# A change to a kernel

A Trainium2 kernel in raw Bass. Each change is traced through the code before it is run; then its result is given, and at the end why.

## The inputs

From the reference program:

~~~python
kernel_name = 'mk_seq_postln_d1_jaxref_r8_310f0e'
~~~

The reference program's inputs, by name, type and shape:

~~~text
L0_attn_x: float32 [16, 512, 128]
L0_attn_Wq: float32 [128, 128]
L0_attn_Wk: float32 [128, 128]
L0_attn_Wv: float32 [128, 128]
L0_attn_Wo: float32 [128, 128]
L0_attn_G1: float32 [128, 8]
L0_attn_G2: float32 [8, 128]
L0_attn_gamma: float32 [128]
L0_attn_beta: float32 [128]
L0_attn_theta: float32 [16, 1, 8]
L0_ffn_router_w: float32 [8, 128]
L0_ffn_rg: float32 [8, 128, 512]
L0_ffn_ru: float32 [8, 128, 512]
L0_ffn_rd: float32 [8, 512, 128]
L0_ffn_sg: float32 [128, 1024]
L0_ffn_su: float32 [128, 1024]
L0_ffn_sd: float32 [1024, 128]
~~~

## The kernel

This version passes the check below. Parts that the changes do not touch are left out, as marked.

~~~python
import concourse.bass as bass
from concourse import mybir
from contextlib import ExitStack
f32 = mybir.dt.float32
f32r = mybir.dt.float32r
bf16 = mybir.dt.bfloat16
i32 = mybir.dt.int32
u32 = mybir.dt.uint32
ALU = mybir.AluOpType
ACT = mybir.ActivationFunctionType
AX = mybir.AxisListType
P = 128
D = 128
B, S = 16, 512
NC = S // P
T = 64
NS = S // T - 1
# ... lines 18 to 26 left out
NB = 6
DIRECT = 10
# ... lines 29 to 36 left out
def build(nc, x, wqk, wvg, g1t, g2, wo, gamma, beta, theta, rwt, rg, ru, rd, sg, su, sd, out):
# ... lines 38 to 40 left out
    with ctx:
        def sb(name, shape, dt=f32):
            return ctx.enter_context(nc.sbuf_tensor(name, shape, dt))
        def sem(name):
            return ctx.enter_context(nc.semaphore(name))
# ... lines 46 to 50 left out
        causal = sb("causal", [P, T])
        before = sb("before", [P, P], bf16)
# ... lines 53 to 87 left out
        VP = sb("VP", [P, 2, 2, NC, 256])
        VN = q_space[:, 4 * S:6 * S].rearrange("p (b c n) -> p b c n", b=2, c=NC)
        VS = q_space[:, 6 * S:8 * S].rearrange("p (c n) -> p c n", c=NC)
        EM = sb("EM", [P, 2, 2, 8, T])
        SM = sb("SM", [P, NS, 128])
        steps = SM[:].rearrange("p k n -> p (k n)")
        shift_by, turns, sines = (steps[:, 2 * PARTS * i:2 * PARTS * (i + 1)].rearrange("p (i a) -> p i a", i=2) for i in range(3))
        angle = steps[:, 6 * PARTS:7 * PARTS]
# ... lines 96 to 129 left out
        def flat_of(t):
            axes = "abcdef"[:len(t.shape) - 1]
# ... lines 132 to 142 left out
        ye = flat(VP)[:, 0:2 * CT * D].rearrange("p (e j d) -> p e j d", e=2, j=CT)
# ... lines 144 to 165 left out
        AV2 = EB2[:, :, 4 * T:8 * T]
# ... lines 167 to 172 left out
        pe_vg = sem("vg_projected")
        pe_kt = sem("k_by_token")
        pe_E = sem("energies")
        pe_S = sem("state_summed")
        pe_av = sem("attention_out")
        pe_sm = sem("crossed_states_read")
        pe_wo = sem("wo_projected")
        pe_x1T = sem("x1_transposed")
        pe_lg = sem("logits")
        pe_gt = sem("shared_gate")
        pe_up = sem("shared_up")
        pe_dn = sem("shared_down")
        a_hh = sem("hidden_hi"); v_hl = sem("hidden_lo"); a_dT = sem("down_copied"); pe_dT = sem("down_turned_back")
# ... lines 186 to 192 stand in the diff
        v_x1 = sem("x1_ready"); v_lg = sem("logits_copied"); v_rt = sem("route_steps"); v_M = sem("choices_ready")
        v_gap = sem("gap_ready"); v_slot = sem("slots_ready"); v_pos = sem("positions_read")
        v_e0 = sem("first_expert_noted"); v_tok = sem("tokens_noted")
        v_M2 = sem("mean_square_steps"); v_P = sem("slot_steps")
        g_c1 = sem("shift1"); g_c2 = sem("shift2"); a_nm = sem("gated_normed"); g_xb = sem("x_beta"); g_r1 = sem("rstd1"); g_r2 = sem("rstd2")
        g_fill = sem("dispatch_table_filled"); g_sc = (sem("rows_dispatched_even"), sem("rows_dispatched_odd"))
        g_q0 = (sem("first_q_by_head_first"), sem("first_q_by_head_second")); g_qm = (sem("q_by_head_first"), sem("q_by_head_second"))
        sp_x1 = sem("sums_stored"); xs_free = sem("sums_kept")
        e_ld = sem("expert_weights_loaded"); e_ldx = sem("expert_rows_loaded"); e_xT = sem("e_transposed"); e_gt = sem("e_gate"); e_gu = sem("e_up"); e_dn = sem("e_down")
        e_hi = sem("e_xhi"); e_lo = sem("e_xlo"); e_silu = sem("e_silu"); e_h = sem("e_hidden"); e_y = sem("e_copied")
        e_w = sem("e_weights_split"); s_ld = sem("shared_loaded"); sd_ld = sem("shared_down_loaded_again"); s_w = sem("shared_split")
        e_ix = sem("e_goal_steps"); e_goal = sem("e_goals")
        e_sc = (sem("e_scattered_even"), sem("e_scattered_odd"))
# ... lines 206 to 210 left out
        def need(eng, s, value):
            if value > 0:
                eng.wait_ge(s, value)
# ... lines 214 to 220 left out
        def shared_turn(b):
            if 2 <= b < DIRECT + 2:
                return b - 2
            return None
        def spare_turn(b, k):
            return 2 * (b - DIRECT - 2) + k
# ... lines 227 to 230 left out
        def q_by_head(eng, par, g2, h, loaded):
            rows = slice(16 * h, 16 * h + 16)
            eng.dma_start(QM[rows, g2, h % 2].rearrange("p t c n -> p (t c n)"),
                          QT[rows, par, g2].rearrange("p t n -> p (t n)")).then_inc(loaded, 16)
# ... lines 235 to 240 left out
            return sf[:, (8 * q + 7) % SF]
        def gates_before(b, c):
            q = shared_turn(b)
            if q is not None:
                return 8 * q + (0, 1, 3, 6)[c]
            if not no_ffn(b):
                return 0
            return 8 * SPARE + spare_turn(b, 0) + ((0, 0, 1, 2) if b == DIRECT + 2 else (1, 2, 2, 2) if b == B - 1 else (1, 1, 2, 2))[c]
        def masks_before_spare(b, k):
            if b == DIRECT + 2:
                return 8 * b + (3, 5)[k]
            return 8 * b + ((-1, 1) if b == B - 1 else (-1, 3))[k]
        def normed_by_act(b):
# ... lines 254 to 267 stand in the diff
            return w.rearrange("p (h d t) -> p h t d", t=2, d=HD)
        def projected_once(f):
            return within(f, 3, DIRECT + 2)
        def no_ffn(b):
            return DIRECT + 2 <= b < B
        def input_bank(n):
            return (UB if n == 1 else PB[0])[:]
        def position_bank(b):
            if no_ffn(b):
                return (UB[:] if b < B - 1 else PB[1])[:, 0:8 * NC]
            return SBK[:, P:P + 8 * NC]
        def stage2(eng, step):
            for e in range(E):
# ... lines 281 to 286 left out
        SPARE, RELOADED, AGAIN = DIRECT, DIRECT + 1, DIRECT + 2
        def rows_stored(b):
            return sum(16 if k < DIRECT + 4 else 32 for k in range(DIRECT + 2, b + 1) if k != B)
# ... lines 290 to 294 left out
        FIRST_JOB = [sum(len(x) for x in JOBS[:g]) for g in range(LATE + 1)]
# ... lines 296 to 298 left out
        def _(sp):
# ... lines 300 to 303 left out
            for dst, src in [(g1t_s, g1t), (g2_s, g2), (wvg_s[:, 0:D], wvg)]:
                sp.dma_start(dst, src).then_inc(ld_g, 16)
            for dst, src in [(bet[:], beta.rearrange("(o d) -> o d", o=1).broadcast_to([P, D])), (wo_s[:], wo), (rwt_s[:], rwt),
                             (gam[:], gamma.rearrange("(o d) -> o d", o=1).broadcast_to([P, D]))]:
                sp.dma_start(dst, src).then_inc(ld_w, 16)
            sp.wait_ge(ld_x, 16)
            sp.dma_start(xin[:, 1], x_v[1]).then_inc(ld_x, 16)
            sp.dma_start(sraw[0], sg).then_inc(s_ld, 16)
            sp.dma_start(sraw[1], su).then_inc(s_ld, 16)
            sp.dma_start(sraw[2].rearrange("p (f d) -> p f d", d=D), sd.rearrange("(f p) d -> p f d", p=P)).then_inc(s_ld, 16)
            sp.wait_ge(c_pool, 1)
            sp.sem_inc(xs_free, 2)
            def load_weights(e, par):
                sp.dma_start(wraw[:, par, 0], rg[e]).then_inc(e_ld, 16)
                sp.dma_start(wraw[:, par, 1], ru[e]).then_inc(e_ld, 16)
                sp.dma_start(wd[:, par], rd[e].rearrange("(f p) d -> p f d", p=P)).then_inc(e_ld, 16)
# ... lines 320 to 332 stand in the diff
                    need(sp, pe_xT, b + 1)
                    need(sp, g_xb, b + 1)
                    sp.dma_start(xin[:, par], x_v[b + 2]).then_inc(ld_x, 16)
                if no_ffn(b) or b == B + 1:
                    need(sp, v_x1, 4 * (b - 1))
                    sp.dma_start(sum_b[b - 2].rearrange("p (c d) -> p c d", c=NC), x1[:, par, :, 0:D]).then_inc(sp_x1b, 16)
                    if b < DIRECT + 4:
                        sp.wait_ge(sp_x1b, rows_stored(b))
                        sp.dma_start(x1t[:, par].rearrange("p c d -> p (c d)"), sum_b[b - 2]).then_inc(m_x1[par], 16)
                    else:
                        n = [late(i) for i in range(LATE)].index(b - 2)
                        sp.dma_start(x1_d[n].rearrange("p (c d) -> p c d", c=NC), x1[:, par, :, 0:D]).then_inc(sp_x1b, 16)
                        sp.wait_ge(sp_x1b, rows_stored(b))
                def double(f, fp, i):
# ... lines 347 to 352 left out
                    for g2 in (0, 1):
                        rows = sq[P // 2 * g2:P // 2 * (g2 + 1), i]
                        for t2 in (0, 1):
                            if i == 0:
                                sp.dma_start(QT[t2::2, fp, :, g2], rows.rearrange("p (t n) -> p t n", t=2)).then_inc(once_ld[0], 16)
                            else:
                                sp.dma_start(KT[t2::2, fp, g2], rows).then_inc(once_ld[1], 16)
# ... lines 360 to 363 left out
                    sp.sem_inc(xs_free, 1)
                if projected_once(b + 1):
                    double(b + 1, 1 - par, 0)
                if shared_turn(b - 1) is not None:
                    keep_sum(shared_turn(b - 1), shared_turn(b - 1))
                if projected_once(b + 1):
                    double(b + 1, 1 - par, 1)
                if within(b, -1, 14):
                    if b == -1:
                        sp.wait_ge(z_qm, 1)
                    need(sp, v_qk, 4 * b + 6)
                    for g2 in (0, 1):
# ... lines 376 to 383 stand in the diff
                    load_weights(0, 0)
                    keep_sum(SPARE, DIRECT)
                if b == B + 1:
                    keep_sum(RELOADED, DIRECT + 1)
                    for n in (B, B + 1):
                        sp.wait_ge(g_sc[n % 2], dispatches(n))
                    load_rows(0, 0)
                    sp.wait_ge(e_ldx, 16)
                    load_rows(1, 1)
                    keep_sum(AGAIN, B - 2)
            stage1(sp, step, range(-1, B + 2))
            def step(e, par):
# ... lines 396 to 435 left out
        def _(gp):
# ... lines 437 to 459 left out
            for n, rows in ((13, slice(0, T)), (14, slice(T, P))):
                gp.wait_ge(c_pool, n)
                g.affine_select(out=causal[rows], in_=causal[rows], compare_op=ALU.is_ge, fill=0.0, base=0,
                                pattern=[[1, T]], channel_multiplier=-1).then_inc(c_pool, 1)
# ... lines 464 to 466 left out
            for n, rows in ((16, slice(0, T)), (17, slice(T, P))):
                hm = headmask[rows].rearrange("p t (h j) -> p t h j", h=4)
# ... lines 469 to 471 left out
            for n, rows in ((18, slice(0, T)), (19, slice(T, P))):
                hm = headmask[rows].rearrange("p t (h j) -> p t h j", h=4)
# ... lines 474 to 485 left out
            g.tensor_tensor(by_copy(wqk_lo), raw_by_copy, by_copy(wqk_hi.bitcast(f32)), ALU.subtract).then_inc(v_wq, 1)
            g.memset(empty[:], 0.0).then_inc(c_pool, 1)
            gp.wait_ge(c_pool, 24)
            g.memset(empty[:].rearrange("p (j w) -> p j w", w=RW)[:, :, D:D + 1], NOWHERE).then_inc(c_pool, 1)
            gp.wait_ge(a_wvg, 2)
            g.tensor_tensor(wvg_lo[:, 0:D].rearrange("p (j t n) -> p j t n", j=2, t=2), groups_swapped(wvg_s),
                            wvg_hi[:, 0:D].bitcast(f32).rearrange("p (j t n) -> p j t n", j=2, t=2), ALU.subtract).then_inc(v_wvg, 1)
            g.tensor_tensor(wvg_lo[:, D:2 * D], wvg_s[:, D:2 * D], wvg_hi[:, D:2 * D].bitcast(f32), ALU.subtract).then_inc(v_wvg, 1)
            gp.wait_ge(z_qm, 1)
            gp.wait_ge(v_qk, 2)
            for g2 in (0, 1):
                for h in range(4, 8):
# ... lines 498 to 510 stand in the diff
                    need(gp, v_ve, 2 * n - 1)
                    g.tensor_tensor(rs[:], ve[:], minus_half[:, 0:NC], ALU.pow).then_inc(g_r1, 1)
                    if normed_by_act(n):
                        need(gp, g_r1, n)
                        g.tensor_tensor(centred1[:], less_mean[:], rs[:], ALU.mult).then_inc(g_c1, 1)
                def split_shared(i):
                    hi, lo = (ws_hi[:, i], ws_lo[:, i]) if i < 2 else (flat(sd_hi), flat(sd_lo))
                    g.tensor_copy(hi, sraw[i]).then_inc(s_w, 1)
                    gp.wait_ge(s_w, 2 * i + 1)
                    g.tensor_tensor(lo, sraw[i], hi.bitcast(f32), ALU.subtract).then_inc(s_w, 1)
                def input_and_bias(n):
                    need(gp, ld_x, 16 * (n + 1))
                    need(gp, v_ln, 8 * (n - 1))
                    g.tensor_tensor(xb[:, n % 2], xin[:, n % 2], bet[:].unsqueeze(1).broadcast_to([P, NC, D]),
                                    ALU.add).then_inc(g_xb, 1)
                def dispatch(n, js):
                    need(gp, g_fill, P)
                    need(gp, v_slot, n - 1)
                    need(gp, v_e0, n - 1)
                    need(gp, v_tok, n - 1)
                    need(gp, a_tw, n - 1)
                    for j in js:
                        if n == B - 1 and j == 4:
                            first_rstd(B)
                        g.indirect_dma_start(out=xg_d, out_offset=bass.IndirectOffsetOnAxis(ap=slot[:, n % 2, j:j + 1], axis=0),
                                             in_=x1[:, n % 2, j % NC, :], in_offset=None, bounds_check=SLOTS - 1,
                                             oob_is_err=False).then_inc(g_sc[n % 2], 16)
# ... lines 538 to 545 stand in the diff
                    gp.wait_ge(g_qm[1], loads_of_q(b))
                    need(gp, pe_E, 8 * b + 2)
                    fill(4 * b - 4)
                    if b == 1:
                        split_shared(2)
                    need(gp, pe_av, 4 * b + 1)
                    fill(4 * b - 3)
# ... lines 553 to 558 stand in the diff
                    q = shared_turn(b)
                    need(gp, pe_av, 4 * b + 1)
                    dispatch(b - 1, (0,))
                    need(gp, pe_S, NS * b + 4)
                    dispatch(b - 1, (1,))
                    need(gp, pe_av, 4 * b + 2)
                    dispatch(b - 1, (2,))
                    first_rstd(b)
                    need(gp, pe_S, NS * b + 6)
                    dispatch(b - 1, (3,))
                    need(gp, pe_gt, 8 * q + 4)
                    dispatch(b - 1, (4,))
                    need(gp, pe_av, 4 * b + 3)
                    dispatch(b - 1, (5,))
                    need(gp, pe_kt, 2 * f + 2)
                    dispatch(b - 1, (6,))
                    need(gp, pe_gt, 8 * q + 7)
                    dispatch(b - 1, (7,))
                elif b == DIRECT + 2:
                    need(gp, pe_av, 4 * b + 1)
                    dispatch(b - 1, (0,))
                    need(gp, pe_S, NS * b + 4)
                    dispatch(b - 1, (1,))
                    first_rstd(b)
                    need(gp, pe_av, 4 * b + 2)
# ... lines 584 to 589 stand in the diff
                    dispatch(b - 1, (7,))
                elif DIRECT + 2 < b < B - 1:
                    need(gp, pe_av, 4 * b)
                    dispatch(b - 1, (0,))
                    need(gp, pe_S, NS * b + 2)
                    dispatch(b - 1, (1,))
                    need(gp, pe_av, 4 * b + 1)
                    dispatch(b - 1, (2,))
                    input_and_bias(b)
                    need(gp, pe_S, NS * b + 4)
                    dispatch(b - 1, (3,))
                    first_rstd(b)
                    need(gp, pe_av, 4 * b + 2)
# ... lines 603 to 610 stand in the diff
                    need(gp, pe_av, 4 * b)
                    dispatch(b - 1, (0,))
                    need(gp, pe_S, NS * b + 2)
                    dispatch(b - 1, (1,))
                    need(gp, pe_av, 4 * b + 1)
                    dispatch(b - 1, (2, 3))
                    need(gp, pe_S, NS * b + 4)
                    dispatch(b - 1, (4, 5))
                    first_rstd(b)
                    need(gp, pe_av, 4 * b + 2)
                    dispatch(b - 1, (6,))
                    need(gp, pe_S, NS * b + 6)
                    dispatch(b - 1, (7,))
                if b == B - 1:
                    dispatch(b, (0,))
                if within(b, 1, B):
                    need(gp, v_ve, 2 * b)
                    g.tensor_tensor(rr[:, 1 - par], vq[:], minus_half[:].rearrange("p (a c) -> p a c", a=2),
                                    ALU.pow).then_inc(g_r2, 1)
                    if normed_by_act(b):
                        need(gp, g_r2, b)
                        g.tensor_tensor(centred2[:], less_mean2[:], rr[:, 1 - par, 0], ALU.mult).then_inc(g_c2, 1)
                if within(b, -1, 14) and not DIRECT + 1 < b < B - 2:
                    input_and_bias(f)
                if b == 0:
# ... lines 636 to 641 stand in the diff
            gp.wait_ge(pe_vg, 2 * B)
            gp.wait_ge(pe_dn, SPARE + 1)
            def split(k, kp):
                for i in (0, 1):
                    need(gp, e_ld, 48 * (k + 1))
                    g.tensor_copy(we_hi[:, kp, i], wraw[:, kp, i]).then_inc(e_w, 1)
                    need(gp, e_w, 4 * k + 2 * i + 1)
                    g.tensor_tensor(we_lo[:, kp, i], wraw[:, kp, i], we_hi[:, kp, i].bitcast(f32),
                                    ALU.subtract).then_inc(e_w, 1)
            split(0, 0)
            gp.wait_ge(sp_x1, 16 * EARLY)
            gp.wait_ge(sp_x1b, rows_stored(B + 1))
            def step(e, par):
# ... lines 655 to 658 left out
                for n, (t0, cnt) in enumerate(GROUPS):
                    need(gp, e_y, 3 * e + n + 1)
                    for t in range(t0, t0 + cnt):
                        g.indirect_dma_start(out=sum_d, out_offset=bass.IndirectOffsetOnAxis(ap=goal_i[:, par, t:t + 1], axis=0),
# ... lines 663 to 675 left out
        def _(act):
# ... lines 677 to 680 left out
            def clear(t, count):
                return a.activation(t.rearrange("p (a n) -> p a n", n=P), zeros[:].unsqueeze(1).broadcast_to([P, count // P, P]), ACT.Copy)
            clear(VP[:, 0].rearrange("p s c n -> p (s c n)"), 4 * 512).then_inc(z_vp, 1)
            act.wait_ge(ld_q, 16)
            hi_by_copy, raw_by_copy = by_copy(wqk_hi), sq[:, 0].rearrange("p (h t d) -> p h t d", t=2, d=HD)
            a.activation(hi_by_copy, raw_by_copy, ACT.Copy).then_inc(a_wq, 1)
            def silu(f, par, i):
# ... lines 688 to 695 left out
                if f == DIRECT + 3:
                    need(act, once_ld[i % 2], 64 * DIRECT)
# ... lines 698 to 700 left out
            def copy_out(b, c, par):
                need(act, pe_av, 4 * b + c + 1)
                need(act, pe_wo, b - 1)
                a.activation(oT[:, par, P * c:P * (c + 1)].rearrange("p (s n) -> p s n", s=2), AV2[:, :, T * c:T * (c + 1)],
                             ACT.Copy).then_inc(a_out, 1)
            def values(f, par, i):
                need(act, pe_vg, 2 * f + i + 1)
                need(act, pe_av, 4 * (f - 1))
                a.activation(VN[:, par, 2 * i:2 * i + 2], PB[i][:].rearrange("p (c n) -> p c n", c=2)[:, :, 0:D], ACT.Copy).then_inc(a_v, 2)
# ... lines 710 to 720 left out
            def hidden_hi(b, f, q=None):
                q = shared_turn(b) if q is None else q
                if q is not None:
# ... lines 724 to 727 left out
                    a.activation(hs_hi[:, f], sf[:, n % SF], ACT.Copy).then_inc(a_hh, 1)
            def copy_down(q):
                need(act, pe_dn, q + 1)
                need(act, pe_dT, q)
                a.activation(down_T(q), UB[:], ACT.Copy).then_inc(a_dT, 1)
# ... lines 733 to 744 left out
            def step(b, par):
                f, fp = b + 1, 1 - par
                front, core = within(b, -1, 14), within(b, 0, B - 1)
                def input_hi(n=f):
                    need(act, pe_xT, n + 1)
                    need(act, pe_vg, 2 * n)
                    a.activation(xhi[:, 0], input_bank(n), ACT.Copy).then_inc(a_xhi, 1)
                def rows_turned():
                    need(act, pe_x1T, b - 1)
                    a.activation(x1T[:], PB[1][:], ACT.Copy).then_inc(a_x1T, 1)
                def rows_hi():
                    need(act, a_x1T, b - 1)
                    a.activation(xhi[:, 1], x1T[:], ACT.Copy).then_inc(a_x1h, 1)
                def keys_by_token():
                    for i in (0, 1):
                        need(act, pe_kt, 2 * f + i + 1)
                        need(act, pe_S, NS * (f - 1))
                        a.activation(Kt[:, fp, 2 * i:2 * i + 2], PB[i][:].rearrange("p (c n) -> p c n", c=2),
                                     ACT.Copy).then_inc(a_kt, 1)
                def opening():
                    input_hi()
                    clear(q_space[:, 0:16 * P], 16 * P).then_inc(z_qm, 1)
                    act.wait_ge(v_ang, 1)
                    a.activation(sines[:], sines[:], ACT.Sin).then_inc(c_sin, 1)
                    act.wait_ge(ld_g, 3 * 16)
                    act.wait_ge(c_g, 1)
                    a.activation(wvg_s[:, D:2 * D], PB[1][:, 0:D], ACT.Copy).then_inc(a_g, 1)
                    act.wait_ge(a_g, 1)
                    a.activation(wvg_hi[:, 0:D].rearrange("p (j t n) -> p j t n", j=2, t=2), groups_swapped(wvg_s), ACT.Copy).then_inc(a_wvg, 1)
                    a.activation(wvg_hi[:, D:2 * D], wvg_s[:, D:2 * D], ACT.Copy).then_inc(a_wvg, 1)
                    clear(q_space[:, 6 * S:8 * S], 2 * S).then_inc(z_vs, 1)
                    for i in range(4):
# ... lines 777 to 785 stand in the diff
                    else:
# ... lines 787 to 793 stand in the diff
                    copy_out(b, 0, par)
                    if b > 0:
                        silu(f, fp, 1)
                    silu(f, fp, 2)
                    copy_out(b, 1, par)
                    silu(f, fp, 3)
                    if b == 0:
# ... lines 801 to 807 stand in the diff
                    if b == 2:
                        input_hi()
                    copy_out(b - 1, 3, 1 - par)
                    if b > 2:
                        scaled(b - 1, par)
                        stage_values(b, par)
                        input_hi()
                        rows_turned()
                        rows_hi()
                        if shared_turn(b - 1) is not None:
# ... lines 818 to 824 stand in the diff
                    copy_out(b, 0, par)
                    shared_silu(b, 0)
                    silu(f, fp, 1)
                    hidden_hi(b, 0)
                    shared_silu(b, 1)
                    second_choice(b, par)
                    hidden_hi(b, 1)
                    copy_out(b, 1, par)
                    shared_silu(b, 2)
                    hidden_hi(b, 2)
                    values(f, fp, 0)
                    shared_silu(b, 3)
                    shared_silu(b, 4)
# ... lines 838 to 842 left out
                    values(f, fp, 1)
                    hidden_hi(b, 5)
                    keys_by_token()
                    shared_silu(b, 6)
                    shared_silu(b, 7)
                    hidden_hi(b, 6)
                    hidden_hi(b, 7)
                def with_spare_pairs():
                    s0, s1 = spare_turn(b, 0), spare_turn(b, 1)
                    if b == DIRECT + 2:
                        copy_out(b - 1, 3, 1 - par)
                        scaled(b - 1, par)
                        stage_values(b, par)
# ... lines 856 to 862 stand in the diff
                    silu(f, fp, 0)
                    if b == DIRECT + 2:
                        rows_turned()
                        rows_hi()
                        copy_out(b, 0, par)
                        silu(f, fp, 1)
                        copy_out(b, 1, par)
                        shared_silu(b, s0, SPARE)
                        silu(f, fp, 2)
                        silu(f, fp, 3)
# ... lines 873 to 878 stand in the diff
                        silu(f, fp, 1)
                        copy_out(b, 0, par)
                        shared_silu(b, s1, SPARE)
                        rows_turned()
                        copy_out(b, 1, par)
                        hidden_hi(b, s1, SPARE)
# ... lines 885 to 892 stand in the diff
                    second_choice(b, par)
                    if b == DIRECT + 2:
# ... lines 895 to 901 stand in the diff
                    copy_out(b, 0, par)
                    shared_silu(b, s1, SPARE)
                    rows_turned()
                    copy_out(b, 1, par)
                    hidden_hi(b, s1, SPARE)
                    copy_out(b, 2, par)
                    second_choice(b, par)
                if b == -1:
                    opening()
                elif b < 2:
                    first_blocks()
                elif b < DIRECT + 2:
                    with_feed_forward()
                elif b < B - 1:
                    with_spare_pairs()
                else:
                    last_block()
# ... lines 919 to 932 stand in the diff
                need(act, pe_gt, n + 1)
                need(act, v_h, n - 1)
                if r == RELOADED and f == 0:
                    need(act, v_hl, 8 * RELOADED)
                a.activation(sf[:, f % 2], (GB[:], EB2[:, 0])[f % 2], ACT.Silu).then_inc(a_sf, 1)
            copy_down(SPARE)
            copy_out(B - 1, 3, 1)
            act.wait_ge(pe_again, 1)
            act.wait_ge(pe_up, 8 * RELOADED)
            a.activation(xhi[:, 1], OB[:], ACT.Copy).then_inc(a_x1h, 1)
            for f in range(3):
                spread_silu(RELOADED, f)
            act.wait_ge(pe_x1T, B - 1)
            a.activation(x1T[:], PB[1][:], ACT.Copy).then_inc(a_x1T, 1)
# ... lines 947 to 952 left out
            a.activation(x1T[:], PB[1][:], ACT.Copy).then_inc(a_x1T, 1)
            act.wait_ge(pe_again, 2)
            act.wait_ge(pe_up, 8 * AGAIN)
            a.activation(xhi[:, 1], OB[:], ACT.Copy).then_inc(a_x1h, 1)
# ... lines 957 to 959 left out
            def split_late(r, n):
                need(act, m_x1T, n)
                a.activation(x1T[:], PB[1][:], ACT.Copy).then_inc(m_a, 1)
                need(act, m_a, n)
                need(act, pe_up, 8 * r)
                a.activation(xhi[:, 1], x1T[:], ACT.Copy).then_inc(a_x1h, 1)
            def step(e, par):
                def split(k, kp, groups):
                    for i in groups:
# ... lines 969 to 972 left out
                        a.activation(xgT_hi[:, kp, P * t0:P * (t0 + n)], PB[(3 * kp + i) % 2][:, 0:P * n],
                                     ACT.Copy).then_inc(e_hi, 1)
# ... lines 975 to 995 left out
            def group(g):
                r = EARLY + g
                def normed(n, cs=range(NC)):
                    i = n % NB
                    need(act, m_s, n + 1)
                    for c in cs:
# ... lines 1002 to 1027 left out
        def _(dve):
# ... lines 1029 to 1080 left out
            def mask(b, par, c):
                if within(b, 0, B - 1):
                    need(dve, pe_av, 4 * b + c - 1)
                    for i in (0, 1):
                        need(dve, pe_E, 8 * b + 2 * c + i + 1)
                        v.tensor_tensor(EM[:, c % 2, i].rearrange("p (r h) n -> p r h n", r=2),
                                        (EG2, EB2)[i][:, :, 0:4 * T].rearrange("p r (h n) -> p r h n", h=4),
                                        causal[:].unsqueeze(1).unsqueeze(1).broadcast_to([P, 2, 4, T]), ALU.mult).then_inc(v_mask, 1)
# ... lines 1089 to 1094 left out
            def shared_add(q, rows, bank=UB):
# ... lines 1096 to 1102 left out
                v.tensor_tensor(xs[:, q % 2], rows, bank[:].rearrange("p (c d) -> p c d", c=NC), ALU.add).then_inc(v_xs, 1)
# ... lines 1104 to 1217 left out
            def step(b, par):
# ... lines 1219 to 1317 left out
                def with_spare_pairs():
                    s0, s1 = spare_turn(b, 0), spare_turn(b, 1)
                    mask_state(b, 0)
                    if b == DIRECT + 2:
# ... lines 1322 to 1421 left out
                elif b < 2:
                    first_blocks()
                elif b < DIRECT + 2:
                    with_feed_forward()
                elif b < B - 1:
# ... lines 1427 to 1477 left out
            def step(e, par):
# ... lines 1479 to 1491 left out
                def split(k, kp, groups):
                    for i in groups:
# ... lines 1494 to 1497 left out
                        cols = slice(P * t0, P * (t0 + n))
# ... lines 1499 to 1511 left out
                def rows(n):
# ... lines 1513 to 1528 left out
                rows(0)
# ... lines 1530 to 1532 left out
                rows(1)
                rows(2)
            stage2(dve, step)
            def group(g):
# ... lines 1537 to 1567 left out
                def last_sum(n, half):
                    i, cs = n % NB, slice(2 * half, 2 * half + 2)
# ... lines 1570 to 1577 left out
                    v.tensor_tensor(ac[:, i, cs], ac[:, i, cs], bank, ALU.add).then_inc(m_sum, 1)
# ... lines 1579 to 1619 left out
        def _(pe):
# ... lines 1621 to 1626 left out
            def project(f, i):
# ... lines 1628 to 1634 left out
                elif i == 1:
                    if f - 1 > DIRECT + 2:
                        need(pe, a_kt, 2 * f)
                    elif shared_turn(f - 1) is not None:
# ... lines 1639 to 1643 left out
                elif i == 2:
# ... lines 1645 to 1649 left out
                cols = slice(P * i, P * (i + 1))
                if once:
                    cols = slice(2 * P * i, 2 * P * (i + 1), 2)
# ... lines 1653 to 1670 left out
            def from_states(b, par, c):
                need(pe, a_out, 4 * b + c)
                need(pe, v_mask, 8 * b + 2 * c + 2)
                need(pe, v_S, NS * b + 2 * c + 1)
                cols = slice(T * c, T * (c + 1))
                for crossed in (1, 0):
                    for s in (0, 1):
                        k, j = 2 * c + s, (s + crossed) % 2
                        rows = slice(T * j, T * j + T)
                        for half in (0, 1):
                            if k > 0:
                                o = T * half + 32 * j
                                ins = t.matmul(AV2[o:o + 32, s, cols], SM[rows, k - 1, 32 * half:32 * half + 32],
                                               QT[rows, par, c // 2, half, P * (c % 2) + T * s:P * (c % 2) + T * (s + 1)],
                                               start=True, stop=False)
                    if crossed:
# ... lines 1687 to 1693 stand in the diff
                        for j in (0, 1):
                            for t2 in (0, 1):
                                o, pair = T * t2 + 32 * j, 32 * (4 * j + 2 * t2 + g)
                                ins = t.matmul(AV2[o:o + 32, s, cols], VP[:, par, s, c, pair:pair + 32], EM[:, c % 2, j, 4 * t2 + 2 * s + g],
                                               start=(2 * c + s == 0 and g == 0), stop=(g == 1))
                ins.then_inc(pe_av, 1)
            def step(b, par):
                f, fp = b + 1, 1 - par
                front, core = within(b, -1, 14), within(b, 0, B - 1)
                back, route = within(b, 1, B), within(b, 2, B + 1)
                def energies(c):
                    if c == 0:
                        need(pe, v_qk, 4 * b + 4)
# ... lines 1707 to 1713 left out
                    for s in (0, 1):
                        tok = slice(T * s, T * (s + 1))
                        for t2 in (0, 1):
                            for r in range(4):
                                rows, o = slice(32 * r, 32 * r + 32), T * ((r + t2) % 2)
                                ins = t.matmul((EG2, EB2)[r // 2][o:o + T, t2, 2 * T * s:2 * T * (s + 1)],
                                               KT[rows, par, t2, P * c + T * s:P * c + T * (s + 1)],
                                               QM[rows, c // 2, :, t2, c % 2, tok], start=True, stop=True)
                                if t2 == 1 and s == 1 and r % 2 == 1:
                                    ins.then_inc(pe_E, 1)
                def state(c, i):
# ... lines 1725 to 1727 left out
                    if k == 0:
                        need(pe, a_kt, 2 * b + 2)
                        need(pe, a_v, 4 * b + 4)
                        if b <= DIRECT + 2:
                            need(pe, v_pos, b)
                    need(pe, v_S, NS * b + k)
                    tok = slice(T * i, T * (i + 1))
# ... lines 1735 to 1741 left out
                def shared_gate(f, q=None):
                    q = shared_turn(b) if q is None else q
                    n = 8 * q + f
                    ff = slice(P * f, P * (f + 1))
# ... lines 1746 to 1751 left out
                    elif f in (0, 1, 3, 6):
# ... lines 1753 to 1755 left out
                def shared_up(f, q=None):
                    q = shared_turn(b) if q is None else q
                    n = 8 * q + f
                    ff = slice(P * f, P * (f + 1))
# ... lines 1760 to 1768 left out
                def states_and_out(c):
                    if c > 0 and core:
                        from_states(b, par, c - 1)
                    elif c == 0 and back:
# ... lines 1773 to 1779 left out
                    elif c == 0 and back:
# ... lines 1781 to 1792 left out
                def values_projected(i):
# ... lines 1794 to 1798 left out
                    for c in (0, 1):
                        tok = slice(P * (2 * i + c), P * (2 * i + c + 1))
                        ins = three_r(PB[i][:, 256 * c:256 * c + 256], tok)
                    ins.then_inc(pe_vg, 1)
                def keys_turned():
                    need(pe, v_qk, 4 * f + 4)
                    for i in (0, 1):
                        need(pe, a_v, 4 * f + 2 * i + 2)
# ... lines 1807 to 1887 left out
                def with_spare_pairs():
                    s0, s1 = spare_turn(b, 0), spare_turn(b, 1)
                    if b == DIRECT + 2:
# ... lines 1891 to 1901 left out
                    if b == DIRECT + 2:
# ... lines 1903 to 1960 left out
                elif b < 2:
                    first_blocks()
                elif b < DIRECT + 2:
                    with_feed_forward()
                elif b < B - 1:
                    with_spare_pairs()
                elif b == B - 1:
                    last_block()
            def turn_x1(b, par):
                need(pe, v_x1, 4 * (b - 1))
                need(pe, a_kt, 2 * last(b) + 2)
                if DIRECT + 2 < b < B - 1:
# ... lines 1973 to 2014 left out
            def v_rows(par, c, half, j, tok):
                return VN[tok, par, c, T * j + 32 * half:T * j + 32 * half + 32]
            stage1(pe, step)
            def spread_pair(r, f):
                n = 8 * r + f
                ff = slice(P * f, P * (f + 1))
# ... lines 2021 to 2034 left out
            def spread_down(r, cs):
                need(pe, v_h, 8 * r + 7)
                need(pe, sd_ld, 16)
                for c in cs:
# ... lines 2039 to 2043 left out
                if NC - 1 in cs:
                    ins.then_inc(pe_dn, 1)
            def turn_again(k, rows):
                need(pe, a_x1h, RELOADED + k)
                need(pe, v_x1l, RELOADED + k)
                for c in range(NC):
                    ins = t.transpose(OB[:, P * c:P * (c + 1)], rows[:, c, 0:D], ident[:])
# ... lines 2051 to 2083 left out
            def step(e, par):
# ... lines 2085 to 2093 left out
                def gate_up(n):
                    cols = slice(P * GROUPS[n][0], P * (GROUPS[n][0] + GROUPS[n][1]))
# ... lines 2096 to 2099 left out
                    for f in range(4):
                        need(pe, e_h, 12 * e + 4 * n + f - 1)
                        ff = slice(P * f, P * (f + 1))
# ... lines 2103 to 2135 left out
            def group(g):
# ... lines 2137 to 2141 left out
                for f in range(8):
                    n = 8 * r + f
                    ff = slice(P * f, P * (f + 1))
# ... lines 2145 to 2164 left out
def kernel(**inputs):
# ... lines 2166 to 2174 left out
    theta = _np.broadcast_to(d["theta"].reshape(2, H // 2, 1, HD), (2, H // 2, 2, HD)).reshape(2, P).T
    arrays = {
        "x": x, "wqk": _np.concatenate([doubled(d["Wq"]), doubled(d["Wk"])], axis=1), "wv": d["Wv"],
        "g1t": d["G1"].T, "g2": d["G2"], "wo": d["Wo"], "gamma": d["gamma"], "beta": d["beta"], "theta": theta,
        "rwt": d["router_w"].T, "rg": d["rg"], "ru": d["ru"], "rd": d["rd"], "sg": d["sg"], "su": d["su"], "sd": d["sd"],
# ... lines 2180 to 2182 left out
    args = [nc.dram_tensor(k, v.shape, _mybir.dt.from_np(v.dtype), kind="ExternalInput").ap() for k, v in arrays.items()]
# ... lines 2184 to 2187 left out
~~~

## The check

Each version is built for the chip and then run in the instruction-level simulator with its race detector on. The run must end, and the outputs must be finite and agree with the reference within bounds. A version can fail by a data race, a semaphore race, a deadlock, NaN or inf, wrong values, a read of memory that it has not written, or a refusal by the build. The simulator fills memory that was never written with NaN and refuses most reads of bytes that still belong to an earlier tile.

## Change 1, to the kernel above

~~~diff
--- before.py
+++ after.py
@@ -186,7 +186,7 @@
         a_x1h = sem("x1hi_ready"); v_x1l = sem("x1lo_ready"); a_sf = sem("shared_silu"); v_h = sem("shared_hidden"); v_xs = sem("shared_added")
         pe_pos = sem("positions")
         a_xhi = sem("xhi_ready"); a_silu = sem("silu_ready"); a_v = sem("v_ready"); a_th = sem("gate_ready")
-        a_vs = sem("values_staged"); g_vp = sem("values_by_pair"); vp_in = sem("values_moved"); z_vs = sem("staging_cleared")
+        a_vs = sem("values_staged"); g_vp = sem("values_by_pair"); vp_in = (sem("values_moved"), sem("second_values_moved")); z_vs = sem("staging_cleared")
         a_kt = sem("kt_ready"); a_out = sem("out_copied"); a_x1T = sem("x1T_ready"); a_tw = sem("route_tanh")
         v_xlo = sem("xlo_ready"); v_qk = sem("qk_turned"); v_mask = sem("energies_masked"); v_S = sem("state_masked")
         v_y = sem("gated"); v_bn = sem("stats"); v_ag = sem("moments"); v_lm = sem("means_negated"); v_ve = sem("variance_eps"); v_ln = sem("ln_steps")
@@ -254,14 +254,24 @@
             return shared_turn(b) is not None
         def normed_before(b):
             return min(max(b - 2, 0), DIRECT)
+        def in_halves(b):
+            return b < 3 or b > DIRECT + 2
+        def parts_before(b):
+            return sum(2 if in_halves(n) else 1 for n in range(b))
+        def parts_for(b, c):
+            return parts_before(b) + (c // 2 if in_halves(b) else 0) + 1
+        def chunks(b, i):
+            return slice(2 * i, 2 * i + 2) if in_halves(b) else slice(0, NC)
         def by_pair(v, rows, upper, t2=None):
             w = v[rows]
             steps = [[40, 4]] if not upper else [[40, 2]]
-            return bass.AP(tensor=w.tensor, offset=w.offset + (16 + 48 * t2 if upper else 0), ap=[list(w.ap[0]), [128, 2 * NC], *steps, [1, 8]])
-        def heads(par, rows, upper, t2=None):
-            w = VN[rows, par]
+            return bass.AP(tensor=w.tensor, offset=w.offset + (16 + 48 * t2 if upper else 0),
+                           ap=[list(w.ap[0]), [128, 2 * w.shape[1]], *steps, [1, 8]])
+        def heads(v, rows, upper, t2=None):
+            w = v[rows]
             steps = [[48, 2]] if not upper else []
-            return bass.AP(tensor=w.tensor, offset=w.offset + (16 + 16 * t2 if upper else 0), ap=[list(w.ap[0]), [64, 2 * NC], *steps, [1, 16]])
+            return bass.AP(tensor=w.tensor, offset=w.offset + (16 + 16 * t2 if upper else 0),
+                           ap=[list(w.ap[0]), [64, 2 * w.shape[1]], *steps, [1, 16]])
         def groups_swapped(w):
             return w[:, 0:D].rearrange("p (t j n) -> p j t n", t=2, j=2)
         def by_copy(w):
@@ -320,13 +330,14 @@
             def load_rows(e, par):
                 sp.dma_start(xg[:, par], xg_r[e]).then_inc(e_ldx, 16)
             xg_r = xg_d.rearrange("(e p j) d -> e p j d", e=E, p=P)
-            def move_values(b, par):
-                need(sp, a_vs, 3 * (b + 1))
-                need(sp, g_vp, 3 * (b + 1))
-                sp.dma_start(VP[T:P, par, 0], VS[0:T]).then_inc(vp_in, 16)
-                sp.dma_start(VP[0:T, par, 1], VS[T:P]).then_inc(vp_in, 16)
+            def move_values(b, par, i=0):
+                cs = chunks(b, i)
+                need(sp, a_vs, 3 * parts_for(b, 2 * i))
+                need(sp, g_vp, 3 * parts_for(b, 2 * i))
+                sp.dma_start(VP[T:P, par, 0, cs], VS[0:T, cs]).then_inc(vp_in[i], 16)
+                sp.dma_start(VP[0:T, par, 1, cs], VS[T:P, cs]).then_inc(vp_in[i], 16)
             def step(b, par):
-                if 0 < b < B:
+                if b < B and not in_halves(b):
                     move_values(b, par)
                 if within(b, 0, 13):
                     need(sp, ld_x, 16 * (b + 2))
@@ -376,8 +387,9 @@
                         need(sp, pe_E, 8 * b + 4 * g2 + 4)
                         for h in range(4 if b == -1 else 8):
                             q_by_head(sp, 1 - par, g2, h, g_qm[g2])
-                        if b == -1 and g2 == 0:
-                            move_values(0, 0)
+                        if in_halves(b + 1) and g2 == 0:
+                            move_values(b + 1, 1 - par, 0)
+                            move_values(b + 1, 1 - par, 1)
                 if b == B:
                     sp.wait_ge(pe_av, 4 * B)
                     sp.dma_start(sd_s, sd.rearrange("(f p) d -> p f d", p=P)).then_inc(sd_ld, 16)
@@ -498,13 +510,14 @@
                     q_by_head(gp, 0, g2, h, g_q0[g2])
             xg_r = xg_d.rearrange("(e p j) d -> e p (j d)", e=E, p=P)
             gp.wait_ge(ld_w, 4 * 16)
-            def pair_values(b, par):
-                need(gp, a_v, 4 * b + 4)
+            def pair_values(b, par, i=0):
+                cs = chunks(b, i)
+                need(gp, a_v, 4 * b + (2 * i + 2 if in_halves(b) else 4))
                 need(gp, pe_av, 4 * (b - 1))
                 need(gp, z_vp, min(b, 1) + 1)
-                g.tensor_copy(by_pair(VP[:, par, 0], slice(0, P), 0), heads(par, slice(0, P), 0)).then_inc(g_vp, 1)
+                g.tensor_copy(by_pair(VP[:, par, 0, cs], slice(0, P), 0), heads(VN[:, par, cs], slice(0, P), 0)).then_inc(g_vp, 1)
                 for t2 in (0, 1):
-                    g.tensor_copy(by_pair(VP[:, par, 1], slice(0, P), 1, t2), heads(par, slice(0, P), 1, t2)).then_inc(g_vp, 1)
+                    g.tensor_copy(by_pair(VP[:, par, 1, cs], slice(0, P), 1, t2), heads(VN[:, par, cs], slice(0, P), 1, t2)).then_inc(g_vp, 1)
             def step(b, par):
                 f = b + 1
                 def first_rstd(n):
@@ -538,8 +551,9 @@
                 def fill(e):
                     gp.dma_start(xg_r[e], empty[:]).then_inc(g_fill, 16)
                 if b == -1:
-                    pair_values(0, 0)
-                elif 0 < b < B:
+                    pair_values(0, 0, 0)
+                    pair_values(0, 0, 1)
+                elif b < B and not in_halves(b):
                     pair_values(b, par)
                 if b in (1, 2):
                     gp.wait_ge(c_pool, 25)
@@ -553,6 +567,9 @@
                     first_rstd(b)
                     need(gp, pe_av, 4 * b + 2)
                     fill(4 * b - 2)
+                    if b == 1:
+                        pair_values(f, 1 - par, 0)
+                        pair_values(f, 1 - par, 1)
                     need(gp, pe_av, 4 * b + 3)
                     fill(4 * b - 1)
                 if 3 <= b < DIRECT + 2:
@@ -584,6 +601,8 @@
                     dispatch(b - 1, (2, 3, 4))
                     need(gp, pe_S, NS * b + 6)
                     dispatch(b - 1, (5,))
+                    pair_values(f, 1 - par, 0)
+                    pair_values(f, 1 - par, 1)
                     need(gp, pe_av, 4 * b + 3)
                     dispatch(b - 1, (6,))
                     need(gp, pe_E, 8 * b + 8)
@@ -603,8 +622,10 @@
                     dispatch(b - 1, (4,))
                     need(gp, pe_S, NS * b + 6)
                     dispatch(b - 1, (5,))
+                    pair_values(f, 1 - par, 0)
                     need(gp, pe_av, 4 * b + 3)
                     dispatch(b - 1, (6,))
+                    pair_values(f, 1 - par, 1)
                     need(gp, pe_E, 8 * b + 8)
                     dispatch(b - 1, (7,))
                 elif b == B - 1:
@@ -636,6 +657,8 @@
                     gp.wait_ge(s_ld, 48)
                     for i in (0, 1):
                         split_shared(i)
+                    for i in (0, 1):
+                        pair_values(f, 1 - par, i)
                 if b >= B - 1:
                     dispatch(b, range(b == B - 1, 2 * NC))
             stage1(gp, step, range(-1, B + 2))
@@ -777,9 +800,10 @@
                         silu(f, fp, i)
                     values(f, fp, 0)
                     values(f, fp, 1)
-                    stage_values(f, fp)
                     input_hi(1)
                     keys_by_token()
+                    stage_values(f, fp, 0)
+                    stage_values(f, fp, 1)
                 def first_blocks():
                     if b > 0:
                         input_hi()
@@ -787,7 +811,6 @@
                         clear(VP[:, 1].rearrange("p s c n -> p (s c n)"), 4 * 512).then_inc(z_vp, 1)
                     if b > 0:
                         copy_out(b - 1, 3, 1 - par)
-                        stage_values(b, par)
                     silu(f, fp, 0)
                     if b == 0:
                         silu(f, fp, 1)
@@ -801,7 +824,9 @@
                         act.wait_ge(c_pool, 25)
                         a.activation(before[:], before_f, ACT.Copy).then_inc(a_bf, 1)
                     values(f, fp, 0)
+                    stage_values(f, fp, 0)
                     values(f, fp, 1)
+                    stage_values(f, fp, 1)
                     copy_out(b, 2, par)
                     keys_by_token()
                 def with_feed_forward():
@@ -818,7 +843,6 @@
                             copy_down(shared_turn(b - 1))
                         silu(f, fp, 0)
                     else:
-                        stage_values(b, par)
                         silu(f, fp, 0)
                         rows_turned()
                         rows_hi()
@@ -856,7 +880,6 @@
                         input_hi()
                         copy_down(shared_turn(b - 1))
                     else:
-                        stage_values(b, par)
                         input_hi()
                         copy_out(b - 1, 3, 1 - par)
                         shared_silu(b, s0, SPARE)
@@ -873,6 +896,8 @@
                         values(f, fp, 0)
                         hidden_hi(b, s0, SPARE)
                         values(f, fp, 1)
+                        stage_values(f, fp, 0)
+                        stage_values(f, fp, 1)
                         copy_out(b, 2, par)
                     else:
                         hidden_hi(b, s0, SPARE)
@@ -885,8 +910,10 @@
                         silu(f, fp, 2)
                         silu(f, fp, 3)
                         values(f, fp, 0)
+                        stage_values(f, fp, 0)
                         copy_out(b, 2, par)
                         values(f, fp, 1)
+                        stage_values(f, fp, 1)
                     if b == DIRECT + 2:
                         shared_silu(b, s1, SPARE)
                     keys_by_token()
@@ -895,7 +922,6 @@
                         hidden_hi(b, s1, SPARE)
                 def last_block():
                     s0, s1 = spare_turn(b, 0), spare_turn(b, 1)
-                    stage_values(b, par)
                     shared_silu(b, s0, SPARE)
                     copy_out(b - 1, 3, 1 - par)
                     hidden_hi(b, s0, SPARE)
@@ -919,14 +945,16 @@
             def second_choice(b, par):
                 need(act, v_gap, b - 1)
                 a.activation(x1[:, par, :, D + 2], gapr[:], ACT.Tanh, scale=0.5).then_inc(a_tw, 1)
-            def stage_values(b, par):
-                need(act, a_v, 4 * b + 4)
-                need(act, vp_in, 32 * b)
+            def stage_values(b, par, i=0):
+                cs = chunks(b, i)
+                need(act, a_v, 4 * b + (2 * i + 2 if in_halves(b) else 4))
+                need(act, vp_in[0], 32 * b)
+                need(act, vp_in[1], 32 * (parts_before(b) - b))
                 if b == 0:
                     act.wait_ge(z_vs, 1)
-                a.activation(by_pair(VS, slice(T, P), 0), heads(par, slice(T, P), 0), ACT.Copy).then_inc(a_vs, 1)
+                a.activation(by_pair(VS[:, cs], slice(T, P), 0), heads(VN[:, par, cs], slice(T, P), 0), ACT.Copy).then_inc(a_vs, 1)
                 for t2 in (0, 1):
-                    a.activation(by_pair(VS, slice(0, T), 1, t2), heads(par, slice(0, T), 1, t2), ACT.Copy).then_inc(a_vs, 1)
+                    a.activation(by_pair(VS[:, cs], slice(0, T), 1, t2), heads(VN[:, par, cs], slice(0, T), 1, t2), ACT.Copy).then_inc(a_vs, 1)
             stage1(act, step)
             def spread_silu(r, f):
                 n = 8 * r + f
@@ -1687,7 +1715,9 @@
                         ins.then_inc(pe_sm, 1)
             def attend(b, par, c):
                 need(pe, pe_sm, 4 * b + c + 1)
-                need(pe, vp_in, 32 * (b + 1))
+                need(pe, vp_in[0], 32 * (b + 1))
+                if in_halves(b) and c > 1:
+                    need(pe, vp_in[1], 32 * (parts_before(b + 1) - b - 1))
                 cols = slice(T * c, T * (c + 1))
                 for g in (0, 1):
                     for s in (0, 1):
~~~

### Trace

1. Hunks in order.
- `vp_in` becomes a pair of semaphores.
- New helpers `in_halves`, `parts_before`, `parts_for`, `chunks`; `by_pair` and `heads` take their chunk count from `w.shape[1]`, and `heads` takes a view.
- SP: `move_values` takes a part i. It runs at the start of step b for whole blocks, and after the g2 == 0 loads of step b for block b+1 in halves.
- GpSimd: `pair_values` takes a part. Its calls move to steps -1, 0, 1, 12, 13 and 14, for the next block.
- ScalarE: `stage_values` takes a part. Its calls move in `opening`, `first_blocks`, `with_feed_forward`, `with_spare_pairs` and `last_block`.
- PE: `attend` waits on `vp_in[0]`, and on `vp_in[1]` for c > 1.
- Buffers touched: VN, VS, VP. Counters: a_v, a_vs, g_vp, vp_in, pe_av, z_vp, z_vs.

2. Helper values. With DIRECT + 2 = 12, halves are blocks 0, 1, 2, 13, 14, 15 and whole blocks are 3 to 12. `parts_before` gives 0, 2, 4, 6 for b = 0..3, 7 for 4, 15 for 12, 16 for 13, 18 for 14, 20 for 15 and 22 for 16. `within(b, 0, B - 1)` names blocks 0 to 15, so `within` is inclusive and the SP branch `within(b, -1, 14)` covers block 15 at step 14.

3. Is each block staged, paired and moved exactly once, in counter order?
- ScalarE: block 0 in `opening`; block 1 at step 0 and block 2 at step 1 in `first_blocks`; blocks 3 to 11 under `if b > 2`; block 12 under `b == DIRECT + 2`; block 13 later in that step; blocks 14 and 15 in the else arm of steps 13 and 14.
- GpSimd: block 0 at -1; 1 at the end of step 0; 2 under `if b == 1`; 3 to 12 by `elif b < B and not in_halves(b)`; 13 in the `b == DIRECT + 2` arm; 14 and 15 in `DIRECT + 2 < b < B - 1`.
- SP: 0, 1, 2 at steps -1, 0, 1; 3 to 12 at their own steps; 13 to 15 at 12 to 14. At step 12 the whole move of 12 comes first.
All three orders ascend, so `3 * parts_for(b, 2 * i)` names the right part: 3 and 6 for block 0, 21 for block 3, 48 for block 12, 51 and 54 for block 13. The counts agree.

4. `vp_in` counts. Each block adds 32 to `vp_in[0]`; each halved block adds 32 to `vp_in[1]`. `attend(0, c>1)` asks 32 * (2 - 0 - 1) = 32; block 2 asks 32 * (6 - 3) = 96; block 13 asks 32 * (18 - 14) = 128; block 15 asks 32 * (22 - 16) = 192. Six halved blocks supply 192.

5. Can two moves in flight feed one wait early? The Trainium skill's DMA page warns that two DMAs sharing a semaphore can fill one another's count. The two DMAs of one part share a semaphore, but the wait asks for both, 32. The next block's move waits for a_vs, and `stage_values` has first waited for `vp_in[0]` at 32 * b and `vp_in[1]` at its full earlier total. Parts 0 and 1 count separately. No increment of a later group can stand in.

6. VS reuse. Stage(1, 0) writes VS chunks 0:2 after `vp_in[0] >= 32` and `vp_in[1] >= 32`. For block 13, part 1 overwrites chunks 2:4 last read by the whole move of block 12, which counts on `vp_in[0]` and reaches 32 * 13; the wait asks that. Block 3 asks 96 and 96. Stage(f, 1) of one block while move part 0 is in flight touches chunks 2:4 against 0:2: disjoint.

7. VN reads. ACT's `values(f, ., i)` writes chunks 2i:2i+2 and adds 2. Part 0 waits for 4f + 2, part 1 for 4f + 4; only earlier values calls in ACT's order can supply these. The overwrite of VN two blocks later needs `pe_av >= 4 * (f - 1)`, which covers all attends of block f - 2, each after `vp_in`, each move after g_vp and a_vs. The chain includes part 1, since attends with c > 1 wait on `vp_in[1]`.

8. VP overwritten too early? Pair(2, .) at step 1 writes VP parity 0, last read by block 0; its wait is `pe_av >= 4`, all of block 0. Pair(13) at step 12 asks 48, block 11 finished. Pair(15) asks 56, block 13 finished. Pair(1) at step 0 needs `z_vp >= 2`, supplied by the parity-1 clear that ACT makes ahead of `silu` in `first_blocks` at b = 0. SP's writes over GpSimd's bytes wait for g_vp of that part.

9. Operands. `VP[:, par, 0, cs]` with two chunks has shape [128, 2, 256]; `[128, 2 * 2]` steps both 128-wide halves of each chunk, and the base offset carries 512 for part 1. `heads` on [128, 2, 128] steps 64 four times. VS[:, cs] is [.., 2, 256]. Whole blocks give 8 steps as before. Partitions come from dim 0 only. The DMA sides are both [64, 2, 256].

10. Does the early SP wait close a cycle? SP at step 0 blocks in `move_values(1, ..)` until GpSimd's end of step 0 and ACT's `values(1, .)`. GpSimd there waits for `s_ld >= 48` and z_vp, both issued earlier. The g2 = 1 loads that follow serve energies of block 1's later chunks; GpSimd asks for them only at step 1 by `g_qm[1]`, after g_vp 12 is given. At step 1, pair(2) sits after `pe_av >= 6`; `values(2, 1)` precedes `copy_out(b, 2)`, and `from_states(3)` needs that copy. No loop.

11. Step 12: GpSimd waits for a_v 56 before its wait on pe_av 51. ACT reaches `values(13, 1)` before `copy_out(12, 2)`, so a_v 56 does not need the later dispatches as far as the printed code shows. Stage(13) needs move 12, issued at SP's step start, fed by stage(12) early in ACT step 12 and pair(12) at GpSimd's step start. Steps 13 and 14: pair(f, 1) follows the wait for pe_av 4b + 3, matching ACT's `values(f, 1)` after `copy_out(b, 2)`. SP's `g_xb >= 14` at step 13 needs attend(13, 0), whose moves were issued at step 12.

12. `opening`: staging now follows `input_hi(1)` and `keys_by_token`. These need pe_xT 2 and pe_kt; x block 1 was loaded in SP's prologue, and `keys_turned` needs v_qk and a_v. SP's first q loads precede the move. PE's remaining waits at step -1 are left out. The printed ones do not name vp_in. `z_vs` is set by ACT's own clear, earlier, and still waited for.

13. Weighing. The riskiest new access is the early overwrite of VP for block f while block b attends; `need(gp, pe_av, 4 * (b - 1))` closes it, because parity f was last read by block b - 1. VS reuse across the whole-to-halves border is closed by the two vp_in waits. What remains is a cycle or an alias in left-out DVE and PE lines. The forecast is a pass.

Verdict before the run: it passes the check (chance of passing: 86 in 100).

### Result

The version passed the check. It also gave the right result on a Trainium2 chip.

## Why change 1 passed

A near version failed with a semaphore race:

~~~text
SemaphoreRace: PE (I-8510) waits for semaphore $152 values_moved >= 32, which can be met by SP (I-77) (incremented it to 16), SP (I-78) (incremented it to 32) and also by SP (I-81) (incremented it to 48), SP (I-82) (incremented it to 64): on hardware the wait may pass after either.
~~~

From that version to this one:

~~~diff
--- before.py
+++ after.py
@@ -187,5 +187,5 @@
         pe_pos = sem("positions")
         a_xhi = sem("xhi_ready"); a_silu = sem("silu_ready"); a_v = sem("v_ready"); a_th = sem("gate_ready")
-        a_vs = sem("values_staged"); g_vp = sem("values_by_pair"); vp_in = sem("values_moved"); z_vs = sem("staging_cleared")
+        a_vs = sem("values_staged"); g_vp = sem("values_by_pair"); vp_in = (sem("values_moved"), sem("second_values_moved")); z_vs = sem("staging_cleared")
         a_kt = sem("kt_ready"); a_out = sem("out_copied"); a_x1T = sem("x1T_ready"); a_tw = sem("route_tanh")
         v_xlo = sem("xlo_ready"); v_qk = sem("qk_turned"); v_mask = sem("energies_masked"); v_S = sem("state_masked")
@@ -335,6 +335,6 @@
                 need(sp, a_vs, 3 * parts_for(b, 2 * i))
                 need(sp, g_vp, 3 * parts_for(b, 2 * i))
-                sp.dma_start(VP[T:P, par, 0, cs], VS[0:T, cs]).then_inc(vp_in, 16)
-                sp.dma_start(VP[0:T, par, 1, cs], VS[T:P, cs]).then_inc(vp_in, 16)
+                sp.dma_start(VP[T:P, par, 0, cs], VS[0:T, cs]).then_inc(vp_in[i], 16)
+                sp.dma_start(VP[0:T, par, 1, cs], VS[T:P, cs]).then_inc(vp_in[i], 16)
             def step(b, par):
                 if b < B and not in_halves(b):
@@ -949,5 +949,6 @@
                 cs = chunks(b, i)
                 need(act, a_v, 4 * b + (2 * i + 2 if in_halves(b) else 4))
-                need(act, vp_in, 32 * parts_before(b))
+                need(act, vp_in[0], 32 * b)
+                need(act, vp_in[1], 32 * (parts_before(b) - b))
                 if b == 0:
                     act.wait_ge(z_vs, 1)
@@ -1715,5 +1716,7 @@
             def attend(b, par, c):
                 need(pe, pe_sm, 4 * b + c + 1)
-                need(pe, vp_in, 32 * parts_for(b, c))
+                need(pe, vp_in[0], 32 * (b + 1))
+                if in_halves(b) and c > 1:
+                    need(pe, vp_in[1], 32 * (parts_before(b + 1) - b - 1))
                 cols = slice(T * c, T * (c + 1))
                 for g in (0, 1):
~~~

The easiest place to break was the count that PE reads between two moves of one block. `move_values(b + 1, 1 - par, 0)` and `move_values(b + 1, 1 - par, 1)` are issued back to back, and nothing makes the second wait for the first to land. PE wants only the first for chunks 0 and 1.

The near version put both on one `vp_in`, with PE waiting for `32 * parts_for(b, c)`, which is 32 for block 0, chunk 0. The message names that wait. SP (I-77) and (I-78) are likely part 0, SP (I-81) and (I-82) part 1. The rule is in the message and on the Trainium skill's DMA page: the DMA engines finish independently, so a later DMA's early increments can fill an earlier DMA's count.

Here `.then_inc(vp_in[i], 16)` separates the parts. The two DMAs of one part still share a semaphore and are awaited together: by `32 * (b + 1)` on `vp_in[0]`, and by `32 * (parts_before(b + 1) - b - 1)` on `vp_in[1]`. The next block cannot fill either count. Its move needs `a_vs`, and `stage_values` first needs `vp_in[0]` at `32 * b` and `vp_in[1]` at `32 * (parts_before(b) - b)`, the full totals. The same waits protect VS before it is rewritten. VP is protected by `need(gp, pe_av, 4 * (b - 1))`.

The trace in hindsight. The forecast was right. Step 5 decided it: parts 0 and 1 count separately, and the next block's move is held behind full totals; step 4's totals (32, 96, 128, 192) recount correctly. Step 12 rested on left-out lines for PE's work at step -1 and for the rest of `keys_turned`, and steps 10 and 11 argued the absence of a cycle from printed lines only. The simulator run settles for its build that no deadlock or reported race arises there. The chip run gave the right result, which is one observation of that run.

To carry over. When one transfer is split into parts issued back to back and a consumer waits for the first part alone, check that every increment of the same semaphore by a later part is ordered after that wait or after the increments that the wait counts, and that the same holds for the next round's increments, as it does here because they wait for the full earlier totals.
